# A change to a kernel

A Trainium2 kernel in Tile. Each change is traced through the code before it is run; then its result is given, and at the end why.

## The inputs

From the reference program:

~~~python
kernel_name = 'mk_perceiver_d1_seqx_r2_68bc5c'
~~~

The reference program's inputs, by name, type and shape:

~~~text
x: float32 [8, 64, 512]
ctx_1024: float32 [8, 1601, 512]
L0_xattn_W: float32 [512, 512]
L0_xattn_b: float32 [512]
L0_attn_wq: float32 [512, 1024]
L0_attn_wk: float32 [512, 1024]
L0_attn_wv: float32 [512, 1024]
L0_attn_wo: float32 [1024, 512]
L0_attn_proj: float32 [64, 64]
L0_attn_w1: float32 [512, 2048]
L0_attn_b1: float32 [2048]
L0_attn_w2: float32 [2048, 512]
L0_attn_b2: float32 [512]
L0_attn_g1: float32 [512]
L0_attn_beta1: float32 [512]
L0_attn_g2: float32 [512]
L0_attn_beta2: float32 [512]
L0_ffn_w_router: float32 [512, 8]
L0_ffn_w0: float32 [8, 512, 1024]
L0_ffn_w1: float32 [8, 512, 1024]
L0_ffn_wo: float32 [8, 1024, 512]
~~~

## The kernel

This version passes the check below.

~~~python
from contextlib import ExitStack
import concourse.bass as bass
import concourse.tile as tile
from concourse import mybir
from concourse.masks import make_identity
from concourse._compat import with_exitstack
F32 = mybir.dt.float32
AF = mybir.ActivationFunctionType
ALU = mybir.AluOpType
AX = mybir.AxisListType
P = 128
B, S, D = 8, 64, 512
LK = 1601
NT = B * S // P
KC = D // P
GK = 512
NG = LK // GK
TAIL = LK - NG * GK
H, DH = 16, 64
FF = 2048
NE, FE = 8, 1024
LN_EPS = 1e-5
RING = 13
AHEAD = 6
@with_exitstack
def perceiver_kernel(
    ctx: ExitStack,
    tc: tile.TileContext,
    x: bass.AP,
    context: bass.AP,
    xw: bass.AP,
    xb: bass.AP,
    wq: bass.AP,
    wk: bass.AP,
    wv: bass.AP,
    wo: bass.AP,
    proj: bass.AP,
    w1: bass.AP,
    b1: bass.AP,
    w2: bass.AP,
    b2: bass.AP,
    g1: bass.AP,
    beta1: bass.AP,
    g2: bass.AP,
    beta2: bass.AP,
    w_router: bass.AP,
    e_w0: bass.AP,
    e_w1: bass.AP,
    e_wo: bass.AP,
    out: bass.AP,
):
    nc = tc.nc
    const = ctx.enter_context(tc.tile_pool(name="const", bufs=1))
    resid = ctx.enter_context(tc.tile_pool(name="resid", bufs=1))
    ring = ctx.enter_context(tc.tile_pool(name="ring", bufs=RING))
    tails = ctx.enter_context(tc.tile_pool(name="tails", bufs=4))
    small = ctx.enter_context(tc.tile_pool(name="small", bufs=2))
    ps = ctx.enter_context(tc.tile_pool(name="ps", bufs=4, space=bass.MemoryType.PSUM))
    dram = ctx.enter_context(tc.tile_pool(name="dram", bufs=1, space=bass.MemoryType.DRAM))
    mn_dram = dram.tile([B * S, D], F32, name="mn_dram")
    def mm_bank(name):
        return ps.tile([P, 512], F32, tag="mm", name=name)
    def acc_bank(name):
        return ps.tile([P, 512], F32, tag="acc", name=name)
    xs = resid.tile([P, NT, D], F32, name="xs")
    x_rows = x.rearrange("(t two) s d -> t (two s) d", two=2)
    for t in range(NT):
        nc.sync.dma_start(xs[:, t, :], x_rows[t])
    streamed, order, issued = {}, [], [0]
    def stream(key, src):
        order.append((key, src))
    for t in range(NT):
        for g in range(NG):
            for h in range(2):
                src = context[2 * t + h, g * GK : (g + 1) * GK, :]
                stream(("ctx", t, g, h), src.rearrange("(p c) d -> p c d", c=GK // P))
        for h in range(2):
            stream(("tail", t, h), context[2 * t + h, NG * GK : LK, :])
    def by_rows(w, r):
        return w[r * 512 : (r + 1) * 512, :].rearrange("(c p) n -> p c n", p=P)
    def by_cols(w, n):
        return w[:, n * 512 : (n + 1) * 512].rearrange("(c p) n -> p c n", p=P)
    for n in range(2):
        stream(("wv", n), by_cols(wv, n))
    for n in range(2):
        stream(("wq", n), by_cols(wq, n))
        stream(("wk", n), by_cols(wk, n))
    for r in range(2):
        stream(("wo", r), by_rows(wo, r))
    for n in range(FF // 512):
        stream(("w1", n), by_cols(w1, n))
        stream(("w2", n), by_rows(w2, n))
    for e in range(NE):
        for n in range(FE // 512):
            stream(("e_w0", e, n), by_cols(e_w0[e], n))
            stream(("e_w1", e, n), by_cols(e_w1[e], n))
            stream(("e_wo", e, n), by_rows(e_wo[e], n))
    place = {key: i for i, (key, _) in enumerate(order)}
    def issue_to(n):
        while issued[0] < min(n, len(order)):
            key, src = order[issued[0]]
            name = "_".join(str(k) for k in key)
            if key[0] == "tail":
                t_ = tails.tile([P, D], F32, tag="tail", name=name)
                nc.sync.dma_start(t_[:TAIL, :], src)
            else:
                t_ = ring.tile([P, 4, 512], F32, tag="ring", name=name)
                nc.sync.dma_start(t_, src)
            streamed[key] = t_
            issued[0] += 1
    def need(*key):
        issue_to(place[key] + 1 + AHEAD)
        return streamed[key]
    ident = const.tile([P, P], F32, name="ident")
    make_identity(nc, ident)
    eps = const.tile([P, 1], F32, name="eps")
    nc.gpsimd.memset(eps, LN_EPS)
    xb_bc = const.tile([P, D], F32, name="xb_bc")
    nc.gpsimd.dma_start(xb_bc, xb.partition_broadcast(P))
    b2_bc = const.tile([P, D], F32, name="b2_bc")
    nc.gpsimd.dma_start(b2_bc, b2.partition_broadcast(P))
    def columns(v, n, name):
        c = const.tile([P, n], F32, name=name)
        nc.gpsimd.dma_start(c, v.rearrange("(c p) -> p c", p=P))
        return c
    g1_c = columns(g1, KC, "g1_c")
    beta1_c = columns(beta1, KC, "beta1_c")
    g2_c = columns(g2, KC, "g2_c")
    beta2_c = columns(beta2, KC, "beta2_c")
    b1_c = columns(b1, FF // P, "b1_c")
    router = const.tile([P, KC, NE], F32, name="router")
    nc.gpsimd.dma_start(router, w_router.rearrange("(c p) e -> p c e", p=P))
    proj2 = const.tile([P, P], F32, name="proj2")
    nc.gpsimd.memset(proj2, 0.0)
    for r in range(2):
        nc.gpsimd.dma_start(proj2[r * DH : (r + 1) * DH, r * DH : (r + 1) * DH], proj)
    mask = const.tile([P, P], F32, name="mask")
    nc.gpsimd.memset(mask, 1.0)
    nc.gpsimd.affine_select(
        out=mask,
        in_=mask,
        compare_op=ALU.is_ge,
        fill=0.0,
        base=0,
        pattern=[[1, P]],
        channel_multiplier=-1,
    )
    nc.gpsimd.memset(mask[0:S, S:P], 0.0)
    enum = const.tile([P, NE], F32, name="enum")
    for e in range(NE):
        nc.gpsimd.memset(enum[:, e : e + 1], float(e - NE))
    ones = const.tile([P, P], F32, name="ones")
    nc.gpsimd.memset(ones, 1.0)
    earlier = const.tile([P, P], F32, name="earlier")
    nc.gpsimd.affine_select(
        out=earlier,
        in_=ones,
        compare_op=ALU.is_gt,
        fill=0.0,
        base=0,
        pattern=[[1, P]],
        channel_multiplier=-1,
    )
    slot = const.tile([P, B * S], F32, name="slot")
    nc.gpsimd.iota(
        slot, pattern=[[1, B * S]], base=1, channel_multiplier=0, allow_small_or_imprecise_dtypes=True
    )
    token = const.tile([P, NT], F32, name="token")
    nc.gpsimd.iota(
        token, pattern=[[P, NT]], base=1, channel_multiplier=1, allow_small_or_imprecise_dtypes=True
    )
    spare = const.tile([P, 1], F32, name="spare")
    nc.gpsimd.iota(
        spare, pattern=[[0, 1]], base=B * S, channel_multiplier=1, allow_small_or_imprecise_dtypes=True
    )
    zero = const.tile([P, D], F32, name="zero")
    nc.gpsimd.memset(zero, 0.0)
    nc.gpsimd.dma_start(out[B * S :, :], zero)
    turn = [0]
    def evacuate(dst, src):
        turn[0] += 1
        if turn[0] % 2:
            nc.vector.tensor_copy(dst, src)
        else:
            nc.scalar.copy(dst, src)
    def layernorm(dst, src, name):
        mv = small.tile([P, NT, 2], F32, tag="mv", name=f"mv_{name}")
        for t in range(NT):
            st = small.tile([P, 6], F32, tag="st", name=f"st_{name}_{t}")
            nc.vector.bn_stats(st, src[:, t, :])
            nc.vector.bn_aggr(mv[:, t, :], st)
        std = small.tile([P, NT], F32, tag="std", name=f"std_{name}")
        nc.scalar.activation(std, mv[:, :, 1], AF.Sqrt, bias=eps)
        rstd = small.tile([P, NT], F32, tag="rstd", name=f"rstd_{name}")
        nc.vector.reciprocal(rstd, std)
        for t in range(NT):
            nc.vector.tensor_scalar(
                dst[:, t, :], src[:, t, :], mv[:, t, 0:1], rstd[:, t : t + 1], ALU.subtract, ALU.mult
            )
    def transposed(dst, src, name, scale=None, shift=None):
        for c in range(KC):
            bank = mm_bank(f"tr_{name}_{c}")
            for t in range(NT):
                nc.tensor.transpose(bank[:, t * P : (t + 1) * P], src[:, t, c * P : (c + 1) * P], ident)
            if scale is None:
                evacuate(dst[:, c, :], bank)
            else:
                nc.vector.tensor_scalar(
                    dst[:, c, :], bank, scale[:, c : c + 1], shift[:, c : c + 1], ALU.mult, ALU.add
                )
    with (
        tc.tile_pool(name="xa", bufs=1) as xa,
        tc.tile_pool(name="xa2", bufs=2) as xa2,
    ):
        w_sb = xa.tile([P, KC, D], F32, tag="w", name="w_sb")
        nc.sync.dma_start(w_sb, xw.rearrange("(c p) h -> p c h", p=P))
        issue_to(AHEAD)
        pn = xa.tile([P, NT, D], F32, tag="pn", name="pn")
        layernorm(pn, xs, "p")
        pb = xa.tile([P, NT], F32, name="pb")
        for t in range(NT):
            prod = xa2.tile([P, D], F32, tag="tmp", name=f"pb_{t}")
            nc.vector.scalar_tensor_tensor(
                prod, pn[:, t, :], 1.0, xb_bc, ALU.mult, ALU.mult, accum_out=pb[:, t : t + 1]
            )
        p_t = xa.tile([P, KC, B * S], F32, tag="pT", name="p_t")
        transposed(p_t, pn, "p")
        pw_t = xa.tile([P, KC, B * S], F32, tag="pn", name="pw_t")
        for hc in range(KC):
            bank = mm_bank(f"pw_{hc}")
            for oc in range(KC):
                nc.tensor.matmul(
                    bank,
                    w_sb[:, oc, hc * P : (hc + 1) * P],
                    p_t[:, oc, :],
                    start=(oc == 0),
                    stop=(oc == KC - 1),
                )
            evacuate(pw_t[:, hc, :], bank)
        w_t = xa.tile([P, KC, D], F32, tag="pT", name="w_t")
        transposed(w_t, w_sb, "w")
        def key_group(t, g, scores):
            width = GK if g < NG else TAIL
            sc = acc_bank(f"sc_{t}_{g}")
            for h in range(2):
                ct = xa2.tile([P, KC, GK], F32, tag="ctxT", name=f"ctxT_{t}_{g}_{h}")
                keys = need("ctx", t, g, h) if g < NG else need("tail", t, h)
                for c in range(KC):
                    bank = mm_bank(f"ct_{t}_{g}_{h}_{c}")
                    if g < NG:
                        for j in range(GK // P):
                            nc.tensor.transpose(
                                bank[:, j * P : (j + 1) * P], keys[:, j, c * P : (c + 1) * P], ident
                            )
                    else:
                        nc.tensor.transpose(
                            bank[:, :TAIL], keys[:TAIL, c * P : (c + 1) * P], ident[:TAIL, :TAIL]
                        )
                    evacuate(ct[:, c, :width], bank[:, :width])
                for c in range(KC):
                    nc.tensor.matmul(
                        sc[h * S : (h + 1) * S, :width],
                        pw_t[:, c, (2 * t + h) * S : (2 * t + h + 1) * S],
                        ct[:, c, :width],
                        start=(c == 0),
                        stop=(c == KC - 1),
                    )
            nc.scalar.activation(
                scores[:, g * GK : g * GK + width], sc[:, :width], AF.Identity, bias=pb[:, t : t + 1]
            )
        def attend(t, scores):
            negmax = small.tile([P, 1], F32, tag="negmax", name=f"negmax_{t}")
            nc.vector.tensor_reduce(negmax, scores, AX.X, ALU.max, negate=True)
            rowsum = small.tile([P, 1], F32, tag="rowsum", name=f"rowsum_{t}")
            nc.scalar.activation(scores, scores, AF.Exp, bias=negmax, accum_out=rowsum)
            rinv = small.tile([P, 1], F32, tag="rinv", name=f"rinv_{t}")
            nc.vector.reciprocal(rinv, rowsum)
            yield
            e_t = xa.tile([P, 4 * NG + 1, P], F32, tag="w", name=f"eT_{t}")
            for g in range(NG + 1):
                bank = mm_bank(f"et_{t}_{g}")
                if g < NG:
                    for j in range(4):
                        k = g * GK + j * P
                        nc.tensor.transpose(bank[:, j * P : (j + 1) * P], scores[:, k : k + P], ident)
                    evacuate(e_t[:, 4 * g : 4 * g + 4, :].rearrange("p j q -> p (j q)"), bank)
                else:
                    nc.tensor.transpose(bank[:TAIL, :P], scores[:, NG * GK : LK], ident)
                    evacuate(e_t[:TAIL, 4 * NG, :], bank[:TAIL, :P])
            av = acc_bank(f"av_{t}")
            for h in range(2):
                for g in range(NG):
                    for j in range(4):
                        nc.tensor.matmul(
                            av[h * S : (h + 1) * S, :],
                            e_t[:, 4 * g + j, h * S : (h + 1) * S],
                            streamed["ctx", t, g, h][:, j, :],
                            start=(g == 0 and j == 0),
                            stop=False,
                        )
                nc.tensor.matmul(
                    av[h * S : (h + 1) * S, :],
                    e_t[:TAIL, 4 * NG, h * S : (h + 1) * S],
                    streamed["tail", t, h][:TAIL, :],
                    start=False,
                    stop=True,
                )
            av_sb = xa2.tile([P, D], F32, tag="tmp", name=f"av_sb_{t}")
            nc.vector.tensor_scalar(av_sb, av, rinv, None, ALU.mult)
            bank = mm_bank(f"avt_{t}")
            for c in range(KC):
                nc.tensor.transpose(bank[:, c * P : (c + 1) * P], av_sb[:, c * P : (c + 1) * P], ident)
            av_t = xa2.tile([P, KC, P], F32, tag="avT", name=f"avT_{t}")
            evacuate(av_t.rearrange("p c q -> p (c q)"), bank)
            o = acc_bank(f"xo_{t}")
            for c in range(KC):
                nc.tensor.matmul(o, av_t[:, c, :], w_t[:, c, :], start=(c == 0), stop=(c == KC - 1))
            o_sb = xa2.tile([P, D], F32, tag="tmp", name=f"o_sb_{t}")
            nc.vector.tensor_tensor(o_sb, o, xb_bc, ALU.add)
            nc.vector.scalar_tensor_tensor(xs[:, t, :], o_sb, 0.0, xs[:, t, :], ALU.max, ALU.add)
            yield
        attending = None
        for t in range(NT):
            scores = xa2.tile([P, LK], F32, tag="scores", name=f"scores_{t}")
            for g in range(NG + 1):
                key_group(t, g, scores)
                if g == 0 and attending is not None:
                    next(attending)
            attending = attend(t, scores)
            next(attending)
        next(attending)
    xin = resid.tile([P, NT, D], F32, name="xin")
    with (
        tc.tile_pool(name="la", bufs=1) as la,
        tc.tile_pool(name="la2", bufs=2) as la2,
    ):
        layernorm(xin, xs, "xin")
        hn = la.tile([P, NT, D], F32, tag="aT", name="hn")
        layernorm(hn, xin, "h")
        h_t = la.tile([P, KC, B * S], F32, tag="hT", name="h_t")
        transposed(h_t, hn, "h", g1_c, beta1_c)
        v_sb = la.tile([P, NT, H, DH + 1], F32, tag="v", name="v_sb")
        nc.gpsimd.memset(v_sb[:, :, :, DH : DH + 1].rearrange("p t h o -> p (t h o)"), 1.0)
        for n in range(2):
            wv_n = need("wv", n)
            for t in range(NT):
                bank = mm_bank(f"v_{n}_{t}")
                for c in range(KC):
                    nc.tensor.matmul(
                        bank,
                        h_t[:, c, t * P : (t + 1) * P],
                        wv_n[:, c, :],
                        start=(c == 0),
                        stop=(c == KC - 1),
                    )
                evacuate(
                    v_sb[:, t, n * 8 : (n + 1) * 8, 0:DH], bank.rearrange("p (h e) -> p h e", e=DH)
                )
        a_t = la.tile([P, H * DH // P, B * S], F32, tag="aT", name="a_t")
        def features(j, which):
            w = need(which, j // 4)
            bank = mm_bank(f"{which}_{j}")
            for c in range(KC):
                nc.tensor.matmul(
                    bank,
                    w[:, c, (j % 4) * P : (j % 4 + 1) * P],
                    h_t[:, c, :],
                    start=(c == 0),
                    stop=(c == KC - 1),
                )
            lin = la2.tile([P, B * S], F32, tag="lin", name=f"lin_{which}_{j}")
            nc.scalar.copy(lin, bank)
            pr = acc_bank(f"pr_{which}_{j}")
            nc.tensor.matmul(pr, proj2, lin, start=True, stop=True)
            ex = la2.tile([P, B * S], F32, tag="ex", name=f"ex_{which}_{j}")
            nc.vector.tensor_scalar_min(ex, pr, 0.0)
            nc.scalar.activation(ex, ex, AF.Exp)
            phi = la2.tile([P, B * S], F32, tag=f"phi_{which}", name=f"phi_{which}_{j}")
            nc.vector.scalar_tensor_tensor(phi, pr, 0.0, ex, ALU.max, ALU.add)
            return phi
        def heads(j, q, k):
            at = la2.tile([P, NT, P], F32, tag="at", name=f"at_{j}")
            masked = []
            for r in range(2):
                rows = slice(r * DH, (r + 1) * DH)
                bank = mm_bank(f"qk_{j}_{r}")
                for t in range(NT):
                    cols = slice(t * P, (t + 1) * P)
                    nc.tensor.matmul(bank[:, cols], k[rows, cols], q[rows, cols], start=True, stop=True)
                m = la2.tile([P, NT, P], F32, tag="masked", name=f"masked_{j}_{r}")
                nc.vector.tensor_tensor(
                    m,
                    bank.rearrange("p (t q) -> p t q", t=NT),
                    mask[:, None, :].to_broadcast([P, NT, P]),
                    ALU.mult,
                )
                masked.append(m)
            for r in range(2):
                bank = acc_bank(f"num_{j}_{r}")
                num = bank[:, : NT * (DH + 1)].rearrange("p (t e) -> p t e", t=NT)
                for t in range(NT):
                    nc.tensor.matmul(
                        num[:, t, :], masked[r][:, t, :], v_sb[:, t, 2 * j + r, :], start=True, stop=True
                    )
                den = small.tile([P, NT], F32, tag="den", name=f"den_{j}_{r}")
                nc.vector.tensor_scalar_add(den, num[:, :, DH], 1e-6)
                rden = small.tile([P, NT], F32, tag="rden", name=f"rden_{j}_{r}")
                nc.vector.reciprocal(rden, den)
                nc.vector.tensor_tensor(
                    at[:, :, r * DH : (r + 1) * DH],
                    num[:, :, 0:DH],
                    rden[:, :, None].to_broadcast([P, NT, DH]),
                    ALU.mult,
                )
            bank = mm_bank(f"att_{j}")
            for t in range(NT):
                nc.tensor.transpose(bank[:, t * P : (t + 1) * P], at[:, t, :], ident)
            evacuate(a_t[:, j, :], bank)
        before = None
        for j in range(H // 2):
            qk = (features(j, "wq"), features(j, "wk"))
            if before is not None:
                heads(*before)
            before = (j, *qk)
        heads(*before)
        wo_r = [need("wo", r) for r in range(2)]
        nchunk = H * DH // P
        for t in range(NT):
            o = acc_bank(f"wo_{t}")
            for c in range(nchunk):
                nc.tensor.matmul(
                    o,
                    a_t[:, c, t * P : (t + 1) * P],
                    wo_r[c // 4][:, c % 4, :],
                    start=(c == 0),
                    stop=(c == nchunk - 1),
                )
            nc.vector.tensor_tensor(xin[:, t, :], o, xin[:, t, :], ALU.add)
        h2n = la.tile([P, NT, D], F32, tag="aT", name="h2n")
        layernorm(h2n, xin, "h2")
        h2_t = la.tile([P, KC, B * S], F32, tag="hT", name="h2_t")
        transposed(h2_t, h2n, "h2", g2_c, beta2_c)
        for t in range(NT):
            nc.gpsimd.tensor_tensor(xin[:, t, :], xin[:, t, :], b2_bc, ALU.add)
            nc.gpsimd.tensor_tensor(xs[:, t, :], xs[:, t, :], xin[:, t, :], ALU.add)
        acc = [acc_bank(f"mlp_{t}") for t in range(NT)]
        def mlp_out(f, hid):
            w = need("w2", f // 4)
            for t in range(NT):
                nc.tensor.matmul(
                    acc[t],
                    hid[:, t * P : (t + 1) * P],
                    w[:, f % 4, :],
                    start=(f == 0),
                    stop=(f == FF // P - 1),
                )
        before = None
        for f in range(FF // P):
            w = need("w1", f // 4)
            bank = mm_bank(f"hid_{f}")
            for c in range(KC):
                nc.tensor.matmul(
                    bank,
                    w[:, c, (f % 4) * P : (f % 4 + 1) * P],
                    h2_t[:, c, :],
                    start=(c == 0),
                    stop=(c == KC - 1),
                )
            hid = la2.tile([P, B * S], F32, tag="lin", name=f"hid_sb_{f}")
            nc.scalar.activation(hid, bank, AF.Gelu, bias=b1_c[:, f : f + 1])
            if before is not None:
                mlp_out(*before)
            before = (f, hid)
        mlp_out(*before)
        for t in range(NT):
            nc.vector.tensor_tensor(xs[:, t, :], acc[t], xs[:, t, :], ALU.add)
    with (
        tc.tile_pool(name="moe", bufs=1) as moe,
        tc.tile_pool(name="moe2", bufs=2) as moe2,
    ):
        mn = moe.tile([P, NT, D], F32, name="mn")
        layernorm(mn, xs, "m")
        for t in range(NT):
            nc.sync.dma_start(mn_dram[t * P : (t + 1) * P, :], mn[:, t, :])
            nc.sync.dma_start(out[t * P : (t + 1) * P, :], xs[:, t, :])
        m_t = moe.tile([P, KC, B * S], F32, name="m_t")
        transposed(m_t, mn, "m")
        bank = mm_bank("router")
        for t in range(NT):
            for c in range(KC):
                nc.tensor.matmul(
                    bank[:, t * NE : (t + 1) * NE],
                    m_t[:, c, t * P : (t + 1) * P],
                    router[:, c, :],
                    start=(c == 0),
                    stop=(c == KC - 1),
                )
        logits = moe.tile([P, NT, NE], F32, name="logits")
        nc.vector.tensor_copy(logits.rearrange("p t e -> p (t e)"), bank[:, : NT * NE])
        full = [P, NT, NE]
        enum_bc = enum[:, None, :].to_broadcast(full)
        def largest(values, name):
            top = moe.tile([P, NT], F32, name=f"top_{name}")
            nc.vector.tensor_reduce(top, values, AX.X, ALU.max)
            which = moe.tile(full, F32, name=f"which_{name}")
            nc.vector.tensor_tensor(which, values, top[:, :, None].to_broadcast(full), ALU.is_equal)
            nc.vector.tensor_tensor(which, which, enum_bc, ALU.mult)
            first = moe.tile([P, NT], F32, name=f"first_{name}")
            nc.vector.tensor_reduce(first, which, AX.X, ALU.min)
            onehot = moe.tile(full, F32, name=f"onehot_{name}")
            nc.vector.tensor_tensor(onehot, enum_bc, first[:, :, None].to_broadcast(full), ALU.is_equal)
            return top, onehot
        top1, hot1 = largest(logits, "1")
        rest = moe.tile(full, F32, name="rest")
        nc.vector.scalar_tensor_tensor(rest, hot1, -3.0e38, logits, ALU.mult, ALU.add)
        top2, hot2 = largest(rest, "2")
        e2 = moe.tile([P, NT], F32, name="e2")
        nc.vector.tensor_tensor(e2, top2, top1, ALU.subtract)
        nc.scalar.activation(e2, e2, AF.Exp)
        r1 = moe.tile([P, NT], F32, name="r1")
        nc.vector.tensor_scalar_add(r1, e2, 1.0)
        nc.vector.reciprocal(r1, r1)
        nc.vector.tensor_tensor(e2, e2, r1, ALU.mult)
        gating = moe.tile(full, F32, name="gating")
        nc.vector.tensor_tensor(gating, hot1, r1[:, :, None].to_broadcast(full), ALU.mult)
        hot2g = moe.tile(full, F32, name="hot2g")
        nc.vector.tensor_tensor(hot2g, hot2, e2[:, :, None].to_broadcast(full), ALU.mult)
        nc.vector.tensor_tensor(gating, gating, hot2g, ALU.add)
        member = moe.tile(full, F32, name="member")
        nc.vector.tensor_tensor(member, hot1, hot2, ALU.add)
        bank = mm_bank("ranks")
        for t in range(1, NT):
            nc.tensor.matmul(
                bank[:, t * NE : NT * NE],
                ones,
                member[:, 0 : NT - t, :].rearrange("p t e -> p (t e)"),
                start=(t == 1),
                stop=False,
                skip_group_check=True,
            )
        nc.tensor.matmul(
            bank[:, : NT * NE],
            earlier,
            member.rearrange("p t e -> p (t e)"),
            start=False,
            stop=True,
            skip_group_check=True,
        )
        rank = moe.tile(full, F32, name="rank")
        flat = "p t e -> p (t e)"
        nc.vector.scalar_tensor_tensor(
            rank.rearrange(flat), bank[:, : NT * NE], 1.0, member.rearrange(flat), ALU.add, ALU.mult
        )
        bank2 = mm_bank("counts")
        for t in range(NT):
            nc.tensor.matmul(
                bank2[:, :NE], ones, member[:, t, :], start=(t == 0), stop=(t == NT - 1)
            )
        counts = moe.tile([P, NE], mybir.dt.int32, name="counts")
        nc.vector.tensor_copy(counts, bank2[:, :NE])
        info = moe.tile([P, NT, NE, 2], F32, name="info")
        nc.vector.tensor_copy(info[:, :, :, 0], token[:, :, None].to_broadcast(full))
        nc.vector.tensor_copy(info[:, :, :, 1], gating)
        _, n_of = nc.values_load_multi_w_load_instructions(
            counts[0:1, :],
            min_val=0,
            max_val=B * S,
            skip_runtime_bounds_check_because="a count of the tokens' one-hot rows, at most one per token",
        )
        def gather(e, i):
            nm, tag = f"{e}_{i}", "0" if i == 0 else "more"
            held = NE if i == 0 else 2
            onehot = moe2.tile([P, NT, P], F32, tag="onehot", name=f"onehot_{nm}")
            nc.vector.tensor_tensor(
                onehot,
                slot[:, i * P : (i + 1) * P][:, None, :].to_broadcast([P, NT, P]),
                rank[:, :, e : e + 1].to_broadcast([P, NT, P]),
                ALU.is_equal,
            )
            bank = mm_bank(f"who_{nm}")
            for t in range(NT):
                nc.tensor.matmul(
                    bank[:, 0:2], onehot[:, t, :], info[:, t, e, :], start=(t == 0), stop=(t == NT - 1)
                )
            who = moe2.tile([P, 2], F32, tag=f"who{tag}", bufs=held, name=f"who_{nm}")
            nc.vector.tensor_copy(who, bank[:, 0:2])
            src = moe2.tile([P, 1], mybir.dt.uint32, tag="src", name=f"src_{nm}")
            nc.vector.tensor_scalar(src, who[:, 0:1], 1.0, 0.0, ALU.subtract, ALU.max)
            none = moe2.tile([P, 1], F32, tag="none", name=f"none_{nm}")
            nc.vector.tensor_scalar(none, who[:, 0:1], 0.0, None, ALU.is_equal)
            dst = moe2.tile([P, 1], mybir.dt.uint32, tag=f"dst{tag}", bufs=held, name=f"dst_{nm}")
            nc.vector.scalar_tensor_tensor(dst, none, spare, src, ALU.mult, ALU.add)
            xg = moe2.tile([P, D], F32, tag=f"xg{tag}", bufs=held, name=f"xg_{nm}")
            nc.gpsimd.indirect_dma_start(
                out=xg,
                out_offset=None,
                in_=mn_dram,
                in_offset=bass.IndirectOffsetOnAxis(ap=src[:, 0:1], axis=0),
                bounds_check=B * S - 1,
                oob_is_err=True,
            )
            return xg, who, dst
        def expert_tile(e, i, xg, who, dst):
            nm = f"{e}_{i}"
            bank = mm_bank(f"xgt_{nm}")
            for c in range(KC):
                nc.tensor.transpose(bank[:, c * P : (c + 1) * P], xg[:, c * P : (c + 1) * P], ident)
            xg_t = moe2.tile([P, KC, P], F32, tag="xgT", name=f"xgT_{nm}")
            evacuate(xg_t.rearrange("p c q -> p (c q)"), bank)
            hids = []
            for n in range(FE // 512):
                banks = []
                for which in ("e_w0", "e_w1"):
                    w = need(which, e, n)
                    bank = mm_bank(f"{which}_{nm}_{n}")
                    for c in range(KC):
                        nc.tensor.matmul(
                            bank, xg_t[:, c, :], w[:, c, :], start=(c == 0), stop=(c == KC - 1)
                        )
                    banks.append(bank)
                act = moe2.tile([P, 512], F32, tag="act", name=f"act_{nm}_{n}")
                nc.scalar.activation(act, banks[0], AF.Silu)
                hid = moe2.tile([P, 512], F32, tag="mid", name=f"mid_{nm}_{n}")
                nc.vector.tensor_tensor(hid, banks[1], act, ALU.mult)
                hids.append(hid)
            y = acc_bank(f"y_{nm}")
            for n in range(FE // 512):
                bank = mm_bank(f"ht_{nm}_{n}")
                for c in range(4):
                    nc.tensor.transpose(
                        bank[:, c * P : (c + 1) * P], hids[n][:, c * P : (c + 1) * P], ident
                    )
                h_t = moe2.tile([P, 4, P], F32, tag="hidT", name=f"hidT_{nm}_{n}")
                evacuate(h_t.rearrange("p c q -> p (c q)"), bank)
                w = need("e_wo", e, n)
                for c in range(4):
                    nc.tensor.matmul(
                        y,
                        h_t[:, c, :],
                        w[:, c, :],
                        start=(n == 0 and c == 0),
                        stop=(n == FE // 512 - 1 and c == 3),
                    )
            y_sb = moe2.tile([P, D], F32, tag="y", name=f"y_sb_{nm}")
            nc.scalar.activation(y_sb, y, AF.Copy, scale=who[:, 1:2])
            nc.gpsimd.indirect_dma_start(
                out=out,
                out_offset=bass.IndirectOffsetOnAxis(ap=dst[:, 0:1], axis=0),
                in_=y_sb,
                in_offset=None,
                bounds_check=B * S + P - 1,
                oob_is_err=True,
                compute_op=ALU.add,
            )
        first = [gather(e, 0) for e in range(NE)]
        for e in range(NE):
            expert_tile(e, 0, *first[e])
            with tc.If(n_of[e] > P):
                expert_tile(e, 1, *gather(e, 1))
                with tc.If(n_of[e] > 2 * P):
                    expert_tile(e, 2, *gather(e, 2))
                    with tc.If(n_of[e] > 3 * P):
                        expert_tile(e, 3, *gather(e, 3))
_INS = [
    "x",
    "ctx_1024",
    "L0_xattn_W",
    "L0_xattn_b",
    "L0_attn_wq",
    "L0_attn_wk",
    "L0_attn_wv",
    "L0_attn_wo",
    "L0_attn_proj",
    "L0_attn_w1",
    "L0_attn_b1",
    "L0_attn_w2",
    "L0_attn_b2",
    "L0_attn_g1",
    "L0_attn_beta1",
    "L0_attn_g2",
    "L0_attn_beta2",
    "L0_ffn_w_router",
    "L0_ffn_w0",
    "L0_ffn_w1",
    "L0_ffn_wo",
]
_OUTS = [((B * S + P, D), "float32")]
def kernel(**inputs):
    import numpy as _np
    import concourse.bacc as _bacc
    import concourse.tile as _tile
    from concourse import mybir as _mybir
    from concourse.bass_utils import run_bass_kernel_spmd as _run
    nc = _bacc.Bacc("TRN2", target_bir_lowering=False, num_devices=1)
    arrays, args = {}, []
    for name in _INS:
        a = _np.ascontiguousarray(inputs[name])
        arrays[f"in_{name}_dram"] = a
        args.append(
            nc.dram_tensor(f"in_{name}_dram", a.shape, _mybir.dt.from_np(a.dtype), kind="ExternalInput").ap()
        )
    for i, (shape, dtype) in enumerate(_OUTS):
        dt = _mybir.dt.from_np(_np.dtype(dtype))
        args.append(nc.dram_tensor(f"out_{i}_dram", shape, dt, kind="ExternalOutput").ap())
    with _tile.TileContext(nc) as tc:
        perceiver_kernel(tc, *args)
    r = _run(nc, [arrays], core_ids=[0])
    return r.results[0]["out_0_dram"][: B * S].reshape(B, S, D)
~~~

## The check

Each version is built for the chip and then run in the instruction-level simulator with its race detector on. The run must end, and the outputs must be finite and agree with the reference within bounds. A version can fail by a data race, a semaphore race, a deadlock, NaN or inf, wrong values, a read of memory that it has not written, or a refusal by the build. The simulator fills memory that was never written with NaN and refuses most reads of bytes that still belong to an earlier tile. Tile gives a tile its slot at its first write; tiles of one tag take their slots in the order in which the code first writes them, while other ready work may be reordered; a deadlock over slots is found when the kernel is built.

## Change 1, to the kernel above

~~~diff
--- before.py
+++ after.py
@@ -600,47 +600,52 @@
                 oob_is_err=True,
             )
             return xg, who, dst
-        def expert_tile(e, i, xg, who, dst):
-            nm = f"{e}_{i}"
+        def turned(nm, xg):
             bank = mm_bank(f"xgt_{nm}")
             for c in range(KC):
                 nc.tensor.transpose(bank[:, c * P : (c + 1) * P], xg[:, c * P : (c + 1) * P], ident)
-            xg_t = moe2.tile([P, KC, P], F32, tag="xgT", name=f"xgT_{nm}")
+            xg_t = moe2.tile([P, KC, P], F32, tag="xgT0" if nm.endswith("_0") else "xgTmore", name=f"xgT_{nm}")
             evacuate(xg_t.rearrange("p c q -> p (c q)"), bank)
-            hids = []
-            for n in range(FE // 512):
-                banks = []
-                for which in ("e_w0", "e_w1"):
-                    w = need(which, e, n)
-                    bank = mm_bank(f"{which}_{nm}_{n}")
-                    for c in range(KC):
-                        nc.tensor.matmul(
-                            bank, xg_t[:, c, :], w[:, c, :], start=(c == 0), stop=(c == KC - 1)
-                        )
-                    banks.append(bank)
+            return xg_t
+        def expert_tile(e, i, xg_t, who, dst, after=None):
+            nm = f"{e}_{i}"
+            def up(which, n):
+                w = need(which, e, n)
+                bank = mm_bank(f"{which}_{nm}_{n}")
+                for c in range(KC):
+                    nc.tensor.matmul(
+                        bank, xg_t[:, c, :], w[:, c, :], start=(c == 0), stop=(c == KC - 1)
+                    )
+                return bank
+            def gated(n, bank0, bank1):
                 act = moe2.tile([P, 512], F32, tag="act", name=f"act_{nm}_{n}")
-                nc.scalar.activation(act, banks[0], AF.Silu)
+                nc.scalar.activation(act, bank0, AF.Silu)
                 hid = moe2.tile([P, 512], F32, tag="mid", name=f"mid_{nm}_{n}")
-                nc.vector.tensor_tensor(hid, banks[1], act, ALU.mult)
-                hids.append(hid)
-            y = acc_bank(f"y_{nm}")
-            for n in range(FE // 512):
+                nc.vector.tensor_tensor(hid, bank1, act, ALU.mult)
+                return hid
+            def hidden_t(n, hid):
                 bank = mm_bank(f"ht_{nm}_{n}")
                 for c in range(4):
-                    nc.tensor.transpose(
-                        bank[:, c * P : (c + 1) * P], hids[n][:, c * P : (c + 1) * P], ident
-                    )
+                    nc.tensor.transpose(bank[:, c * P : (c + 1) * P], hid[:, c * P : (c + 1) * P], ident)
                 h_t = moe2.tile([P, 4, P], F32, tag="hidT", name=f"hidT_{nm}_{n}")
                 evacuate(h_t.rearrange("p c q -> p (c q)"), bank)
+                return h_t
+            def down(n, h_t, cs):
                 w = need("e_wo", e, n)
-                for c in range(4):
+                for c in cs:
                     nc.tensor.matmul(
-                        y,
-                        h_t[:, c, :],
-                        w[:, c, :],
-                        start=(n == 0 and c == 0),
-                        stop=(n == FE // 512 - 1 and c == 3),
+                        y, h_t[:, c, :], w[:, c, :], start=(n == 0 and c == 0), stop=(n == 1 and c == 3)
                     )
+            hid0 = gated(0, up("e_w0", 0), up("e_w1", 0))
+            bank0 = up("e_w0", 1)
+            h_t0 = hidden_t(0, hid0)
+            hid1 = gated(1, bank0, up("e_w1", 1))
+            y = acc_bank(f"y_{nm}")
+            down(0, h_t0, range(3))
+            h_t1 = hidden_t(1, hid1)
+            down(0, h_t0, [3])
+            said = after() if after is not None else None
+            down(1, h_t1, range(4))
             y_sb = moe2.tile([P, D], F32, tag="y", name=f"y_sb_{nm}")
             nc.scalar.activation(y_sb, y, AF.Copy, scale=who[:, 1:2])
             nc.gpsimd.indirect_dma_start(
@@ -652,15 +657,23 @@
                 oob_is_err=True,
                 compute_op=ALU.add,
             )
-        first = [gather(e, 0) for e in range(NE)]
-        for e in range(NE):
-            expert_tile(e, 0, *first[e])
-            with tc.If(n_of[e] > P):
-                expert_tile(e, 1, *gather(e, 1))
-                with tc.If(n_of[e] > 2 * P):
-                    expert_tile(e, 2, *gather(e, 2))
-                    with tc.If(n_of[e] > 3 * P):
-                        expert_tile(e, 3, *gather(e, 3))
+            return said
+        def overflow(e, i):
+            xg, who, dst = gather(e, i)
+            expert_tile(e, i, turned(f"{e}_{i}", xg), who, dst)
+        with tc.manual_schedule(engines={mybir.EngineType.PE}):
+            first = [gather(e, 0) for e in range(NE)]
+            xg_t = turned("0_0", first[0][0])
+            for e in range(NE):
+                def following(e=e):
+                    return turned(f"{e + 1}_0", first[e + 1][0]) if e + 1 < NE else None
+                xg_t = expert_tile(e, 0, xg_t, *first[e][1:], after=following)
+                with tc.If(n_of[e] > P):
+                    overflow(e, 1)
+                    with tc.If(n_of[e] > 2 * P):
+                        overflow(e, 2)
+                        with tc.If(n_of[e] > 3 * P):
+                            overflow(e, 3)
 _INS = [
     "x",
     "ctx_1024",
~~~

### Trace

1. Hunks, in order.
- Hunk 1a: `expert_tile` loses its transposes of `xg`, which move to `turned(nm, xg)`. The tag `xgT` becomes `xgT0` or `xgTmore`, each two slots of [P, 4, 128] F32. The bank is still tag `mm`.
- Hunk 1b: the rest of `expert_tile` becomes `up`, `gated`, `hidden_t` and `down`. Tags `act`, `mid`, `hidT`, `mm` and `acc` stay; the order of PE work changes, and `after()` runs between two parts of the `y` accumulation.
- Hunk 2: `expert_tile` returns `said`; `overflow` is added; the expert loop sits in `tc.manual_schedule(engines={mybir.EngineType.PE})`, and the transposes of expert e+1 are written inside expert e.

2. Names and tags. `nm.endswith("_0")` is true for "0_0" to "7_0", and false for "e_1", "e_2", "e_3", so overflow tiles use only `xgTmore`. `down` reads `y` from the enclosing scope, and `y = acc_bank(...)` comes before the first `down` call. `following(e=e)` binds e at definition; at e = 7 it returns None and nothing reads it. `*first[e][1:]` supplies `who, dst`, in the order of the parameters. These close.

3. Space. One tag of 2 × 2048 B was added, so the sum is needed in bytes per partition, with 32 B padding.
- const: ident 512, eps 32, xb_bc and b2_bc 4096, four column tiles 128, b1_c 64, router 128, proj2 512, mask 512, enum 32, ones and earlier 1024, slot 2048, token and spare 64, zero 2048. Total 11200.
- resid 16384; ring 13 × 8192 = 106496; tails 8192; small 9 tags × 2 × 32 = 576. Running total 142848.
- moe: mn and m_t 16384, small tiles 1760. Running total 160992.
- moe2: onehot, xgmore, xgT0, xgTmore, act, mid, hidT and y at 4096 each = 32768; xg0 8 × 2048 = 16384; who, dst, src and none 768. That is 49920.

The sum is 210912. The Trainium skill, on SBUF size, gives 224 KiB less 16 KiB of DMA scratch, about 208 KiB = 212992 B. About 2,000 B remain. The `la` phase needs 142848 + 65792 = 208640, so the new peak is in the expert phase, and it fits narrowly.

4. `mm` banks, four slots, PE in written order. Could the PE wait on a bank whose release needs later PE work?
- Gathers: eight `who` banks in turn, each freed by `nc.vector.tensor_copy(who, bank[:, 0:2])`, which depends only on its own matmuls. The fifth waits for the first copy, which needs no later PE instruction.
- Expert 0: xgt_0_0, then e_w0_0_0_0, e_w1_0_0_0, e_w0_0_0_1, ht_0_0_0, e_w1_0_0_1, ht_0_0_1, xgt_1_0.
- ht_0_0_0 takes the slot of xgt_0_0, already evacuated, since the `up` matmuls read its copy. Its transposes wait for hid0, which needs e_w0 n=0 and e_w1 n=0, both earlier on the PE.
- e_w1_0_0_1 takes the slot of e_w0_0_0_0, released by the Silu for `act`. ht_0_0_1 takes that of e_w1_0_0_0, released by the multiply into hid0. xgt_1_0 takes that of e_w0_0_0_1, released by the second Silu.

Every release depends on PE work written earlier. A middle expert, e = 4, repeats it; at e = 7 the last bank is absent. No cycle.

5. `acc` and accumulation. `y` receives c = 0, 1, 2 of n = 0, then c = 3, then n = 1, c = 0 to 3. Start is set only at n = 0, c = 0; stop only at n = 1, c = 3. Does a transpose between them clear written bits? The Trainium skill's PSUM page says clearing covers the 2 KiB bank containing the output; ht_1 and xgt_{e+1} are in other banks, since each [P, 512] F32 tile fills one. `FE // 512` is 2, so `n == 1` is the old last trip. The sum is the same eight products.

6. `hidT`, `mid` and `act`, two slots each. h_t0 is read by `down(0, [3])` after h_t1 is evacuated. Both live together, using exactly two slots. The next expert's h_t0 waits for `down(0, [3])`, already earlier on the PE. hid0 and hid1 likewise coexist in two slots.

7. `xgT0`. xgT_{e+1}_0 is written while expert e is unfinished. Slots: xgT_0_0 in slot 0, xgT_1_0 in slot 1, xgT_2_0 in slot 0 during expert 1. The last read of xgT_0_0 is `up("e_w1", 1)` of expert 0, long before. Could an overflow tile take a slot while xgT_{e+1}_0 stays live across the If? Overflow writes `xgTmore`, so no; with one shared two-slot tag, three overflow tiles would have met the live one. At e = 4, xgT_5_0 survives the If in its own slot. At nesting depth 3, `xgTmore` turns over after each overflow tile's `up` calls. Closed by the new tag expression.

8. Gather data. `turned("0_0", first[0][0])` reads xg_0_0 after its indirect DMA, and xg0 has `held` = 8 slots, so all eight coexist. The gathers need only `mn_dram`, `src` and free slots, none of which depends on expert output. Reading xg_{e+1} inside expert e therefore adds no backward dependence.

9. Weight ring. Expert e's six tiles sit at base + 6e + 0..5: w0, w1, wo for n = 0, then n = 1. Needs now run 0, 1, 3, 4, 2, 2, 5. `issue_to` only moves forward, in list order. `need("e_w1", e, 1)` issues up to 6e + 10, whose slot was held by 6e − 3; `need("e_wo", e, 1)` issues up to 6e + 11, held by 6e − 2. Both are tiles of expert e − 1, whose last readers are its main tile and its If, earlier in the code. At e = 0 those are MLP weights, finished before. Inside the If every `need` asks for something already issued, so no conditional DMA is created. At e = 7, `min(n, len(order))` caps the list. No deadlock there.

10. Branches and the scatter. If blocks are scheduled as units; xgT_{e+1}_0 is written outside, before the If, and read outside, after it, so a skipped branch leaves no unwritten read. The `y_sb` activation and the accumulating scatter are unchanged, with dependencies tracked by Tile. The body of `manual_schedule` is not printed; its name and argument point to PE in written order, and step 4 shows that order is feasible.

11. Legality. Transposes, matmuls, evacuations and the gated multiply keep their shapes. `bank1` is the only PSUM input beside SBUF `act`, within the limit of one PSUM tensor input on VectorE.

12. Weighing. No fault was found. The riskiest new access is the early write of xgT_{e+1}_0 held across the If, closed by the separate `xgT0` and `xgTmore` tags. The remaining doubts are the margin of about 2,000 B and the unseen `manual_schedule` around conditional blocks. The forecast is a pass.

Verdict before the run: it passes the check (chance of passing: 82 in 100).

### Result

The version passed the check. It also gave the right result on a Trainium2 chip.

## Why change 1 passed

A near version deadlocked:

~~~text
DeadlockException: Deadlock detected!
Tile e_w1_2_0_3117 (needed by I-3118, InstDMACopy from kernel.py::108) is waiting for a slot of tag 'ring' of pool 'ring' (bufs=13); all of that tag's slots are held by e_w0_0_0_2319, e_w0_0_1_2387, e_w0_1_0_2786, e_w0_1_1_2806, e_w0_2_0_3110, e_w1_0_0_2339, e_w1_0_1_2415, e_w1_1_0_2793, e_w1_1_1_2820, e_wo_0_0_2367, e_wo_0_1_2435, e_wo_1_0_2804, e_wo_1_1_2850.
Tile xgT_0_1_2886 (needed by I-2861, BassTileConditionalBlock from kernel.py::671) is waiting for a slot of tag 'xgT' of pool 'moe2' (bufs=2); only 1 of that tag's slots is held (by xgT_1_0_2848), but this control-flow block can't start until as many are free as its body uses.
[cut]
~~~

From that version to this one:

~~~diff
--- before.py
+++ after.py
@@ -605,5 +605,5 @@
             for c in range(KC):
                 nc.tensor.transpose(bank[:, c * P : (c + 1) * P], xg[:, c * P : (c + 1) * P], ident)
-            xg_t = moe2.tile([P, KC, P], F32, tag="xgT", name=f"xgT_{nm}")
+            xg_t = moe2.tile([P, KC, P], F32, tag="xgT0" if nm.endswith("_0") else "xgTmore", name=f"xgT_{nm}")
             evacuate(xg_t.rearrange("p c q -> p (c q)"), bank)
             return xg_t
~~~

The place most likely to break is `after()`: expert 0 writes `xgT_1_0` before its `tc.If(n_of[e] > P)` block, and the `up` calls of expert 1, written after that block, are its last readers. So one turned tile stays live across every If except that of e = 7.

The deciding rule comes from the message: a control-flow block "can't start until as many are free as its body uses". In the near version all turned tiles share `tag="xgT"` with bufs=2. The overflow tiles 0_1, 0_2 and 0_3 are all turned inside the block. With `xgT_1_0` holding one slot, the block waits. `xgT_1_0` is freed only after expert 1's matmuls, which PE keeps behind the block, so the wait is a cycle.

The ring entry is likely downstream. `e_w1_2_0` comes 13 ring tiles after `e_w0_0_0`, whose remaining reader is `expert_tile(0, 1, ...)` and its nested successors in the same block.

`tag="xgT0" if nm.endswith("_0") else "xgTmore"` gives the overflow tiles their own two slots, free when the block starts, while the live tile stays in `xgT0`. The version before the change turned tiles inside `expert_tile`, so none was live across an If.

The trace in hindsight. The forecast was right, and step 7 decided it: it asked whether an overflow tile could need a slot while `xgT_{e+1}_0` is live, and closed on the tag line. Its account, "three overflow tiles would have met the live one", is looser than the message's block-start rule.

Step 6 is false in "after h_t1 is evacuated": `down(0, [3])` follows h_t1's transposes on PE, but nothing makes it wait for the evacuation. Step 6 is also false in "hid0 and hid1 likewise coexist": with PE in written order the transposes that read hid0 precede `up("e_w1", 1)`, whose bank hid1 needs, so hid0 has been read in full before hid1 is written. Step 8 is false in "need only `mn_dram`, `src` and free slots": `gather` also reads `slot`, `rank`, `info` and `spare`, none of them expert output.

The sums in step 3 recount correctly, about 2,000 B spare. Step 10 rested on the unprinted `manual_schedule`. The pass settles that this build fits and finds no cycle.

To carry over. When a change makes a tile live across a conditional block, check whether the block's body draws on the same tag: the message shows that the block waits until as many slots are free as its body uses, so a live tile whose readers come after the block can deadlock it.
